# Layer 1 residual tile loads: prefetch of the first two tiles of each batch on the sync engine

A Trainium2 kernel in raw Bass, reviewed for correctness before it was run.

## The reference

~~~python
import numpy as np
import jax
import jax.numpy as jnp
def _softmax(x, axis=-1):
    return jax.nn.softmax(x, axis=axis)
def _gelu(x):
    return jax.nn.gelu(x, approximate=True)
def _silu(x):
    return jax.nn.silu(x)
def _sigmoid(x):
    return jax.nn.sigmoid(x)
def _layernorm(x, axis=-1, eps=1e-5):
    m = jnp.mean(x, axis=axis, keepdims=True)
    v = jnp.var(x, axis=axis, keepdims=True)
    return (x - m) / jnp.sqrt(v + eps)
def _scatter_add(tgt, idx, src, axis=0):
    return tgt.at[idx].add(src)
def _segment_sum(src, seg, n):
    return jax.ops.segment_sum(src, seg, n)
kernel_name = 'mk_conv_seq_d2_conv_nchw512_3c52a3'
def setup_inputs(seed: int = 0):
    np.random.seed(seed)
    _w = jnp.asarray
    def _rec_inputs():
        import jax
        import jax.numpy as jnp
        _gk = jax.random.key(seed)
        x = -0.0002928 + 1 * jax.random.normal(jax.random.fold_in(_gk, 1), (8, 512, 32, 32), jnp.float32)
        return x
    x = _rec_inputs()
    def _L0_conv_setup():
        import jax, jax.numpy as jnp
        import numpy as np
        GROUPS = 32
        def group_norm(x, scale, bias, groups=GROUPS, eps=1e-05):
            B, C, H, W = x.shape
            xf = x.astype(jnp.float32).reshape(B, groups, C // groups, H, W)
            mean = xf.mean(axis=(2, 3, 4), keepdims=True)
            var = xf.var(axis=(2, 3, 4), keepdims=True)
            xf = (xf - mean) * jax.lax.rsqrt(var + eps)
            xf = xf.reshape(B, C, H, W)
            return (xf * scale[None, :, None, None] + bias[None, :, None, None]).astype(x.dtype)
        key = jax.random.key(seed)
        ks = jax.random.split(key, 7)
        B, C, H, W = (8, 512, 32, 32)
        x = jax.random.normal(ks[0], (B, C, H, W), dtype=jnp.float32)
        gn_scale = jnp.ones((C,), jnp.float32)
        gn_bias = jnp.zeros((C,), jnp.float32)
        qkv_w = jax.random.normal(ks[1], (3 * C, C), jnp.float32) * (1.0 / np.sqrt(C))
        qkv_b = jnp.zeros((3 * C,), jnp.float32)
        proj_w = jax.random.normal(ks[2], (C, C), jnp.float32) * (1.0 / np.sqrt(C))
        proj_b = jnp.zeros((C,), jnp.float32)
        return {'x': x, 'gn_scale': gn_scale, 'gn_bias': gn_bias, 'qkv_w': qkv_w, 'qkv_b': qkv_b, 'proj_w': proj_w, 'proj_b': proj_b}
    _L0_conv_all = _L0_conv_setup()
    _L0_conv_in = {k: v for k, v in _L0_conv_all.items() if k in ('gn_scale', 'gn_bias', 'qkv_w', 'qkv_b', 'proj_w', 'proj_b', )}
    del _L0_conv_all
    def _L1_conv_setup():
        import jax, jax.numpy as jnp
        import numpy as np
        B, C, H, W = (2, 512, 64, 64)
        DQK = C // 8
        key = jax.random.key(seed)
        ks = jax.random.split(key, 8)
        s = 0.05
        return {'x': jax.random.normal(ks[0], (B, C, H, W), jnp.float32), 'Wq': jax.random.normal(ks[1], (DQK, C), jnp.float32) * s, 'bq': jax.random.normal(ks[2], (DQK,), jnp.float32) * s, 'Wk': jax.random.normal(ks[3], (DQK, C), jnp.float32) * s, 'bk': jax.random.normal(ks[4], (DQK,), jnp.float32) * s, 'Wv': jax.random.normal(ks[5], (C, C), jnp.float32) * s, 'bv': jax.random.normal(ks[6], (C,), jnp.float32) * s, 'gamma': jax.random.normal(ks[7], (1,), jnp.float32)}
    _L1_conv_all = _L1_conv_setup()
    _L1_conv_in = {k: v for k, v in _L1_conv_all.items() if k in ('Wq', 'bq', 'Wk', 'bk', 'Wv', 'bv', 'gamma', )}
    del _L1_conv_all
    return {
        "x": x,
        "L0_conv_gn_scale": _L0_conv_in["gn_scale"],
        "L0_conv_gn_bias": _L0_conv_in["gn_bias"],
        "L0_conv_qkv_w": _L0_conv_in["qkv_w"],
        "L0_conv_qkv_b": _L0_conv_in["qkv_b"],
        "L0_conv_proj_w": _L0_conv_in["proj_w"],
        "L0_conv_proj_b": _L0_conv_in["proj_b"],
        "L1_conv_Wq": _L1_conv_in["Wq"],
        "L1_conv_bq": _L1_conv_in["bq"],
        "L1_conv_Wk": _L1_conv_in["Wk"],
        "L1_conv_bk": _L1_conv_in["bk"],
        "L1_conv_Wv": _L1_conv_in["Wv"],
        "L1_conv_bv": _L1_conv_in["bv"],
        "L1_conv_gamma": _L1_conv_in["gamma"],
    }
def reference(x, L0_conv_gn_scale, L0_conv_gn_bias, L0_conv_qkv_w, L0_conv_qkv_b, L0_conv_proj_w, L0_conv_proj_b, L1_conv_Wq, L1_conv_bq, L1_conv_Wk, L1_conv_bk, L1_conv_Wv, L1_conv_bv, L1_conv_gamma):
    import jax
    import jax.numpy as jnp
    def _L0_conv_ref(x, gn_scale, gn_bias, qkv_w, qkv_b, proj_w, proj_b):
        import jax, jax.numpy as jnp
        import numpy as np
        GROUPS = 32
        def group_norm(x, scale, bias, groups=GROUPS, eps=1e-05):
            B, C, H, W = x.shape
            xf = x.astype(jnp.float32).reshape(B, groups, C // groups, H, W)
            mean = xf.mean(axis=(2, 3, 4), keepdims=True)
            var = xf.var(axis=(2, 3, 4), keepdims=True)
            xf = (xf - mean) * jax.lax.rsqrt(var + eps)
            xf = xf.reshape(B, C, H, W)
            return (xf * scale[None, :, None, None] + bias[None, :, None, None]).astype(x.dtype)
        B, C, H, W = x.shape
        num_heads = 8
        head_dim = C // num_heads
        N = H * W
        h = group_norm(x, gn_scale, gn_bias)
        hf = h.reshape(B, C, N)
        qkv = jnp.einsum('oc,bcn->bon', qkv_w, hf) + qkv_b[None, :, None]
        q, k, v = jnp.split(qkv, 3, axis=1)
        q = q.reshape(B, num_heads, head_dim, N)
        k = k.reshape(B, num_heads, head_dim, N)
        v = v.reshape(B, num_heads, head_dim, N)
        scale = 1.0 / np.sqrt(head_dim).astype(np.float32)
        attn = jnp.einsum('bhcn,bhcm->bhnm', q * scale, k)
        attn = jax.nn.softmax(attn, axis=-1)
        out = jnp.einsum('bhnm,bhcm->bhcn', attn, v)
        out = out.reshape(B, C, N)
        out = jnp.einsum('oc,bcn->bon', proj_w, out) + proj_b[None, :, None]
        return x + out.reshape(B, C, H, W)
    def _L1_conv_ref(x, Wq, bq, Wk, bk, Wv, bv, gamma):
        import jax, jax.numpy as jnp
        import numpy as np
        B, C, H, W = (2, 512, 64, 64)
        DQK = C // 8
        b, c, h, w = x.shape
        n = h * w
        xf = x.reshape(b, c, n)
        q = jnp.einsum('dc,bcn->bnd', Wq, xf) + bq
        k = jnp.einsum('dc,bcn->bdn', Wk, xf) + bk[:, None]
        scores = jnp.einsum('bnd,bdm->bnm', q, k)
        atten = jax.nn.softmax(scores, axis=-1)
        v = jnp.einsum('dc,bcn->bdn', Wv, xf) + bv[:, None]
        res = jnp.einsum('bcj,bij->bci', v, atten)
        out = res.reshape(b, c, h, w) * gamma + x
        return out
    def _gn(v, G=32, eps=1e-5):
        B_, C_, H_, W_ = v.shape
        g = v.reshape(B_, G, C_ // G, H_, W_)
        m = jnp.mean(g, axis=(2, 3, 4), keepdims=True)
        s = jnp.var(g, axis=(2, 3, 4), keepdims=True)
        return ((g - m) / jnp.sqrt(s + eps)).reshape(v.shape)
    def _ln_c(v, eps=1e-6):
        m = jnp.mean(v, axis=1, keepdims=True)
        s = jnp.var(v, axis=1, keepdims=True)
        return (v - m) / jnp.sqrt(s + eps)
    def _ln_t(v, eps=1e-5):
        m = jnp.mean(v, axis=-1, keepdims=True)
        s = jnp.var(v, axis=-1, keepdims=True)
        return (v - m) / jnp.sqrt(s + eps)
    def _to_tokens(v):
        B_, C_, H_, W_ = v.shape
        return v.reshape(B_, C_, H_ * W_).transpose(0, 2, 1)
    def _from_tokens(t, like):
        B_, C_, H_, W_ = like.shape
        return t.transpose(0, 2, 1).reshape(B_, C_, H_, W_)
    x = _L0_conv_ref(x, L0_conv_gn_scale, L0_conv_gn_bias, L0_conv_qkv_w, L0_conv_qkv_b, L0_conv_proj_w, L0_conv_proj_b)
    x = _L1_conv_ref(x, L1_conv_Wq, L1_conv_bq, L1_conv_Wk, L1_conv_bk, L1_conv_Wv, L1_conv_bv, L1_conv_gamma)
    return x
_drawn_inputs = setup_inputs
def setup_inputs(seed=0):
    import zlib
    import numpy as np
    out = dict(_drawn_inputs(seed))
    spreads = {'L0_conv_gn_scale': (1.0, 0.2),
     'L0_conv_gn_bias': (0.0, 0.1),
     'L0_conv_qkv_b': (0.0, 0.1),
     'L0_conv_proj_b': (0.0, 0.1)}
    factors = {'L1_conv_bq': 7.372, 'L1_conv_bk': 8.0, 'L1_conv_bv': 8.0}
    for name, (base, spread) in spreads.items():
        noise = np.random.default_rng([zlib.crc32(name.encode()), seed]).standard_normal(out[name].shape)
        drawn = base * np.exp(spread * noise) if base else spread * noise
        out[name] = jnp.asarray(drawn.astype(out[name].dtype))
    for name, factor in factors.items():
        out[name] = (out[name] * factor).astype(out[name].dtype)
    return out
~~~

## The kernel before

This version passed the check below.

Parts that the change does not touch are left out, as marked.

~~~python
from contextlib import ExitStack
import concourse.bass as bass
from concourse import mybir
F32 = mybir.dt.float32
F32R = mybir.dt.float32r
I32 = mybir.dt.int32
ALU = mybir.AluOpType
ACT = mybir.ActivationFunctionType
AX_X = mybir.AxisListType.X
P = 128
B, C, N = 8, 512, 1024
KC = C // P
BANK = 512
HALVES = N // BANK
HEADS, HD = 8, 64
PAIRS = HEADS // 2
QT = N // P
KT = N // P
UNIT = 4
UQ = UNIT * P // 2
GROUP = 16
DQK = 64
EPS = 1e-5
S_BANK, T_BANK, O_BANK = 0, 4, 6
QK_ITEMS = 2 * PAIRS * HALVES
V_ITEMS = N // P
PJ_ITEMS = KC * HALVES
STEPS = HEADS * QT
UNITS = STEPS // UNIT
def layer0(nc, x, w_qkv, w_proj, gn_scale, gn_bias, b_qk, b_v, b_proj, eye, x1_dram):
    q_dram = [nc.dram_tensor(f"q_{p}_scratch", (C, N), F32, kind="Internal").ap() for p in ("hi", "lo")]
    k_dram = [nc.dram_tensor(f"k_{p}_scratch", (C, N), F32, kind="Internal").ap() for p in ("hi", "lo")]
    v_dram = nc.dram_tensor("v_scratch", (HEADS, N, HD), F32, kind="Internal").ap()
    with ExitStack() as ctx:
        def sb(name, shape, dt=F32):
            return ctx.enter_context(nc.sbuf_tensor(name, shape, dt))
        def sem(name):
            return ctx.enter_context(nc.semaphore(name))
        ps = ctx.enter_context(nc.psum_tensor("ps0", [P, 8, BANK], F32))
# ... lines 40 to 96 left out
        o_chain = sem("o_chain")
        o_done = sem("o_done")
        o_moved = [sem(f"o_moved_{i}") for i in range(2)]
        xr_in = sem("xr_in")
# ... lines 101 to 112 left out
        SPLITS = KC + 1
# ... lines 114 to 120 left out
        NEWTON = 4
        GN_LINKS = 16 + 3 * NEWTON
        with nc.Block() as block:
            @block.sync
            def _(sp):
# ... lines 126 to 146 left out
                with sp.Fori(0, B) as b:
# ... lines 148 to 152 left out
                    for i in range(QK_ITEMS):
# ... lines 154 to 159 left out
                        if i in (1, 2):
                            if i == 1:
                                for slot in range(2):
                                    sp.wait_ge(v_stored[slot], v_count)
                            load_v(i - 1, i - 1)
                        if 5 <= i < 11:
                            if i == 5:
                                for slot in range(2):
                                    sp.wait_ge(qk_stored[slot], b * 16 * QK_ITEMS + 64)
                            load_stack(slice(0, HD), 0, i - 5)
                    for n in range(6):
                        load_stack(slice(HD, P), 1, n)
                    h_count = sp.to_reg(b * SPLITS + SPLITS)
                    qk_count = sp.to_reg(b * 16 * QK_ITEMS + 16 * QK_ITEMS)
                    for slot in range(2):
                        sp.wait_ge(qk_stored[slot], qk_count)
                    sp.wait_ge(h_lo_done, h_count)
                    load_x((b + 1) % B)
# ... lines 178 to 192 left out
            def _(pool):
                def move_unit(u, slot, head_pair, e, half):
                    if slot is not None:
                        pool.wait_ge(o_done, u + 1)
                    for part in range(2):
                        for c in range(2):
                            dst = ho[part][e * HD:(e + 1) * HD, bass.ds(head_pair, 1),
                                           half * BANK + c * UQ:half * BANK + (c + 1) * UQ]
                            src = o_stage[c * HD:(c + 1) * HD, slot, part:part + 1, :]
                            pool.dma_start(dst.bitcast(F32), src.bitcast(F32)).then_inc(o_moved[slot], 16)
                pool.wait_ge(w_hi_done, 1)
                nc.gpsimd.tensor_tensor(w_parts[1][2], w_raw[2], w_parts[0][2].bitcast(F32), ALU.subtract).then_inc(wv_lo_done, 1)
# ... lines 205 to 273 left out
            def _(dve):
# ... lines 275 to 364 left out
                def unit_out(u, par, wait_stage, k_stage):
# ... lines 366 to 372 left out
                    nc.vector.tensor_tensor(o_stage[:, par, 1, :], r_bc[:, par, :], o_stage[:, par, 0, :].bitcast(F32),
                                            ALU.subtract).then_inc(o_done, 1)
                def pair_steps(s0, u0, back, pair, first, last):
                    for i in range(2 * QT):
# ... lines 377 to 391 left out
                        if last:
# ... lines 393 to 395 left out
                            if i % UNIT != 0:
                                piece = i - i // UNIT - 1
                                if piece < 2 * KC:
                                    norm_stats(b_next, piece // 2, piece % 2)
                                else:
                                    norm_chain(b_next, piece - 2 * KC)
                    if last:
                        norm_chain(b_next, 4)
                def qk_lo(b, i):
                    tile = i // 2
# ... lines 406 to 435 left out
                with dve.Fori(0, B) as b:
                    b_next = b + 1
                    for i in range(V_ITEMS):
                        dve.wait_ge(qkv_ready, b * (QK_ITEMS + V_ITEMS) + i + 1)
# ... lines 440 to 442 left out
                    for i in range(QK_ITEMS - 1):
                        if i == QK_ITEMS - 2:
                            row_max(b * STEPS, 0)
                        qk_lo(b, i)
                    for slot in range(2):
                        dve.wait_ge(v_stored[slot], b * V_ITEMS * 8 + V_ITEMS * 8)
                    over_pairs(dve, b, pair_steps)
                    unit_out(b * UNITS + UNITS - 1, 1, True, (b * UNITS + UNITS - 2) * 32)
# ... lines 451 to 462 left out
            def _(pe):
                THREE = ((0, 0), (0, 1), (1, 0))
# ... lines 465 to 486 left out
                            last = nc.tensor.transpose(ps[:, T_BANK + j, k * P:(k + 1) * P],
                                                       pr[:, t % 2, (4 * j + k) * P:(4 * j + k + 1) * P], ident[:])
                        last.then_inc(t_ready, 1)
                def sums_across(par):
                    for j in range(2):
                        last = nc.tensor.transpose(ps[:, O_BANK + par, UQ + j * P:UQ + (j + 1) * P], r_rep[:, j, :], ident[:])
                    last.then_inc(pv_ready, 1)
                def values(par, e, k_tiles):
                    for k in k_tiles:
                        for c in range(2):
                            nc.tensor.matmul(ps[c * HD:(c + 1) * HD, O_BANK + par, 0:UQ], v_sb[:, e, k, :],
                                                    pt[:, par, k, c * UQ:(c + 1) * UQ], start=(k == 0), stop=(k == KT - 1))
                def project(k, items):
                    for j in items:
                        o, half = j // 2, j % 2
                        for n, (w, h) in enumerate(THREE):
                            last = nc.tensor.matmul(ps[:, j, :], wp[w][:, k, o * P:(o + 1) * P],
                                                    ho[h][:, k, half * BANK:(half + 1) * BANK],
                                                    start=(k == 0 and n == 0), stop=(k == KC - 1 and n == 2))
                        if k == KC - 1:
                            last.then_inc(pj_ready, 1)
                        elif j == PJ_ITEMS - 1:
                            last.then_inc(pj_read, 1)
                def pair_steps(s0, u0, back, pair, first, last):
                    for i in range(2 * QT):
                        if not (last and i == 2 * QT - 1):
                            j = i + 1
                            if not (first and j == 1):
                                pe.wait_ge(exp_done, s0 + i)
                            if j % QT == 0:
                                e = (j // QT) % 2
                                h = pair * 2 + j // QT
                                pe.wait_ge(qk_loaded[e], head_loads(s0, j // QT) * 96)
                            scores(s0 + j, (j // QT) % 2, j % QT)
                        if not (first and i < UNIT):
                            k = i // UNIT - 1
                            if i % UNIT == 0:
                                pe.wait_ge(t_act, s0 + i)
                                pe.wait_ge(v_loaded[(k // 2) % 2], head_loads(s0, k // 2) * 16)
                                if not (first and k < 2):
                                    pe.wait_ge(o_done, u0 + k - 1 if first else back + k + 1)
                            values(k % 2, (k // 2) % 2, range(2 * (i % UNIT), 2 * (i % UNIT) + 2))
                            if i % UNIT == UNIT - 1:
                                pe.wait_ge(rep_done, u0 + k + 1)
                                sums_across(k % 2)
                        if last and i == 2 * QT - 1:
                            for slot in range(2):
                                pe.wait_ge(o_moved[slot], (b * UNITS + 4) * 32)
                            pe.wait_ge(exp_done, s0 + i)
                            project(0, range(0, 2))
                        pe.wait_ge(exp_done, s0 + i + 1)
                        if not (first and i == 0):
                            pe.wait_ge(t_act, s0 + i)
                            pe.wait_ge(t_dve, s0 + i)
                        if first and i == 0:
                            pe.wait_ge(qk_lo_done, b * QK_ITEMS + 14)
                        transposes(i % QT)
                        if last and i == 2 * QT - 1:
                            project(0, range(2, 4))
                        if first and i == 0:
                            queries_keys(b, QK_ITEMS - 1)
                        if first and i == UNIT - 1:
                            pe.wait_ge(qk_lo_done, b * QK_ITEMS + 16)
                def head_loads(s0, d):
                    return (s0 + 2 * QT * (d // 2)) // (2 * QT) + 1
                pe.wait_ge(wv_lo_done, 1)
                with pe.Fori(0, B) as b:
                    for i in range(V_ITEMS):
                        if i >= 4:
                            pe.wait_ge(v_done, b * V_ITEMS + i - 3)
                        for k in range(KC):
                            if i == 0:
                                pe.wait_ge(h_lo_done, b * SPLITS + k + 1)
                            if i == V_ITEMS // 2 and k == KC - 1:
                                pe.wait_ge(h_lo_done, b * SPLITS + SPLITS)
                            for n, (h, w) in enumerate(THREE):
                                last = nc.tensor.matmul(ps[:, i % 4, :], ho[h][:, k, i * P:(i + 1) * P],
                                                        wq[w][:, k, 2 * C:3 * C],
                                                        start=(k == 0 and n == 0), stop=(k == KC - 1 and n == 2))
                        last.then_inc(qkv_ready, 1)
                    pe.wait_ge(w_lo_done, 2)
                    for i in range(QK_ITEMS - 1):
                        if i == QK_ITEMS - 2:
                            pe.wait_ge(qk_lo_done, b * QK_ITEMS + 10)
                            pe.wait_ge(qk_loaded[0], (b * PAIRS + 1) * 96)
                            scores(b * STEPS, 0, 0)
                        queries_keys(b, i)
                    pe.wait_ge(w_lo_done, 3)
                    pe.wait_ge(qk_lo_done, b * QK_ITEMS + 12)
                    over_pairs(pe, b, pair_steps)
                    pe.wait_ge(o_done, b * UNITS + UNITS - 2)
                    pe.wait_ge(t_act, b * STEPS + STEPS)
                    values(1, 1, range(KT // 2))
                    pe.wait_ge(t_dve, b * STEPS + STEPS)
                    values(1, 1, range(KT // 2, KT))
                    pe.wait_ge(rep_done, b * UNITS + UNITS)
                    sums_across(1)
                    project(0, range(4, 6))
                    for slot in range(2):
                        pe.wait_ge(o_moved[slot], (b * UNITS + 4 * 2) * 32)
                    project(1, range(0, 6))
                    pe.wait_ge(o_done, b * UNITS + UNITS)
                    project(0, range(6, 8))
                    project(1, range(6, 8))
                    for k in range(2, KC):
                        for slot in range(2):
                            pe.wait_ge(o_moved[slot], (b * UNITS + 4 * (k + 1)) * 32)
                        project(k, range(PJ_ITEMS))
                    pe.wait_ge(pj_done, b * PJ_ITEMS + 1)
def layer1(nc, x1_dram, w_qk, w_v, b_qk, b_v, gamma, eye, out):
    L1_STEPS, L1_UNITS = QT, QT // UNIT
    OUTS = L1_UNITS * KC
    LAST = L1_STEPS - 1
    SPLITS = ((0, 1), (2,), (3,), ())
    with ExitStack() as ctx:
        def sb(name, shape, dt=F32):
            return ctx.enter_context(nc.sbuf_tensor(name, shape, dt))
        def sem(name):
            return ctx.enter_context(nc.semaphore(name))
        ps = ctx.enter_context(nc.psum_tensor("ps1", [P, 8, BANK], F32))
        wqk = [sb(f"wqk_{p}", [P, KC, P], F32R) for p in ("hi", "lo")]
        wv = [sb(f"wv_{p}", [P, KC, C], F32R) for p in ("hi", "lo")]
        x_sb = sb("x_sb", [P, 2, N])
        xs = [sb(f"xs_{p}", [P, KC, N], F32R) for p in ("hi", "lo")]
        q_lo = sb("q_lo", [DQK, N], F32R)
        q_st = sb("l1_q_st", [P, N], F32R)
        k_hh = sb("l1_k_hh", [P, N], F32R)
        k_ll = sb("l1_k_ll", [P, N], F32R)
        vt = [sb(f"vt_{p}", [P, KT, C], F32R) for p in ("hi", "lo")]
        v_tmp = sb("v_tmp", [P, 3, BANK])
        pt = [sb(f"l1_pt_{p}", [P, 2, KT, UNIT * P], F32R) for p in ("hi", "lo")]
        pr = sb("l1_pr", [P, 2, N])
        x_res = sb("x_res", [P, 2, BANK])
        o_sb = sb("o_sb", [P, 2, BANK])
        r_rep = sb("l1_r_rep", [P, UNIT, P])
        r_bc = sb("l1_r_bc", [P, 2, BANK])
        ident = sb("l1_ident", [P, P])
        bv_row = sb("l1_bv_row", [P, C])
        par = sb("l1_par", [P, 2])
        neg_max = sb("l1_neg_max", [P, 4])
        row_sum = sb("l1_row_sum", [P, 2, UNIT])
        r_inv = sb("l1_r_inv", [P, UNIT])
        bqk_sb, gamma_sb = par[:, 0:1], par[:, 1:2]
        raw_qk = v_tmp[:].rearrange("p a n -> p (a n)")[:, 0:KC * P].rearrange("p (k o) -> p k o", k=KC)
        first_x = pt[1][:, 1, :, :].bitcast(F32).rearrange("p t q -> p (t q)").rearrange("p (k n) -> p k n", k=KC)
        raw_v = pr[:].rearrange("p a n -> p (a n)").rearrange("p (k o) -> p k o", k=KC)
        consts_in = sem("l1_consts_in")
        wqk_in = sem("wqk_in")
        wv_in = sem("wv_in")
        first_x_in = [sem(f"first_x_in_{k}") for k in range(KC)]
        x_in = [sem(f"l1_x_in_{i}") for i in range(2)]
        w_hi_done = sem("l1_w_hi_done")
        setup_done = sem("l1_setup_done")
        x_hi_done = sem("x_hi_done")
        x_lo_done = sem("x_lo_done")
        qk_ready = sem("qk_ready")
        v_ready = sem("v_ready")
        qk_hi_done = sem("l1_qk_hi_done")
        qk_lo_done = sem("l1_qk_lo_done")
        stacked = sem("stacked")
        v_tmp_done = sem("v_tmp_done")
        v_hi_done = sem("v_hi_done")
        v_lo_done = sem("v_lo_done")
        s_ready = sem("l1_s_ready")
        max_done = sem("l1_max_done")
        exp_done = sem("l1_exp_done")
        t_ready = sem("l1_t_ready")
        t_hi = sem("t_hi")
        t_lo = sem("t_lo")
        inv_done = sem("l1_inv_done")
        rep_done = sem("l1_rep_done")
        bc_ready = sem("bc_ready")
        bc_done = sem("l1_bc_done")
        pv_ready = sem("l1_pv_ready")
        o_scaled = sem("o_scaled")
        o_done = sem("l1_o_done")
        res_in = [sem(f"res_in_{i}") for i in range(2)]
        out_stored = [sem(f"out_stored_{i}") for i in range(2)]
        with nc.Block() as block:
            @block.sync
            def _(sp):
                def load_x(b, k):
                    sp.dma_start(x_sb[:, k % 2, :], x1_dram[b, k * P:(k + 1) * P, :]).then_inc(x_in[k % 2], 16)
                def load_res(b, j):
                    half, c = j // KC, j % KC
                    sp.dma_start(x_res[:, j % 2, :], x1_dram[b, c * P:(c + 1) * P, half * BANK:(half + 1) * BANK]
                                 ).then_inc(res_in[j % 2], 16)
                sp.dma_start(raw_qk, w_qk.rearrange("(k p) o -> p k o", p=P)).then_inc(wqk_in, 16)
                for k in range(KC):
                    sp.dma_start(first_x[:, k, :], x1_dram[0, k * P:(k + 1) * P, :]).then_inc(first_x_in[k], 16)
                sp.dma_start(bqk_sb, b_qk).then_inc(consts_in, 16)
                sp.dma_start(gamma_sb, gamma.broadcast_to([P, 1])).then_inc(consts_in, 16)
                sp.dma_start(bv_row[:], b_v.broadcast_to([P, C])).then_inc(consts_in, 16)
                sp.dma_start(ident[:], eye).then_inc(consts_in, 16)
                sp.dma_start(raw_v, w_v.rearrange("(k p) o -> p k o", p=P)).then_inc(wv_in, 16)
                with sp.Fori(0, B) as b:
                    b_next = (b + 1) % B
                    for k in range(2):
                        sp.wait_ge(x_lo_done, b * KC + k + 3)
                        load_x(b_next, k)
                    for half in range(HALVES):
                        cols = slice(half * BANK, (half + 1) * BANK)
                        sp.wait_ge(qk_lo_done, b * 2 + half + 1)
                        for dst, src in ((q_st[DQK:P, cols], q_lo[:, cols]), (k_hh[0:DQK, cols], k_hh[DQK:P, cols]),
                                         (k_ll[0:DQK, cols], k_ll[DQK:P, cols])):
                            sp.dma_start(dst.bitcast(F32), src.bitcast(F32)).then_inc(stacked, 16)
                    for j in range(OUTS):
                        if j in (2, 3):
                            sp.wait_ge(x_lo_done, b * KC + KC + j - 1)
                            load_x(b_next, j)
                        if j >= 2:
                            sp.wait_ge(o_done, b * OUTS + j - 1)
                        load_res(b, j)
                    stored = sp.to_reg(b * OUTS * 8 + OUTS * 8)
                    for slot in range(2):
                        sp.wait_ge(out_stored[slot], stored)
            @block.gpsimd
            def _(pool):
                with pool.Fori(0, B) as b:
                    for j in range(OUTS):
                        half, c = j // KC, j % KC
                        pool.wait_ge(o_done, b * OUTS + j + 1)
                        pool.dma_start(out[b, c * P:(c + 1) * P, half * BANK:(half + 1) * BANK],
                                       o_sb[:, j % 2, :]).then_inc(out_stored[j % 2], 16)
                for slot in range(2):
                    pool.wait_ge(out_stored[slot], B * OUTS * 8)
            @block.scalar
            def _(act):
                def split_hi(b_next, k):
                    act.wait_ge(x_in[k % 2], (b_next - 1) * 32 + (k // 2) * 16 + 16)
                    nc.scalar.activation(xs[0][:, k, :], x_sb[:, k % 2, :], ACT.Copy).then_inc(x_hi_done, 1)
                def v_hi(b, i):
                    act.wait_ge(v_tmp_done, b * V_ITEMS + i + 1)
                    nc.scalar.activation(vt[0][:, i, :], v_tmp[:, i % 3, :], ACT.Copy).then_inc(v_hi_done, 1)
                def exp(b, t):
                    act.wait_ge(max_done, b * L1_STEPS + t + 1)
                    nc.scalar.activation(pr[:, t % 2, :],
                                         ps[:, S_BANK + 2 * (t % 2):S_BANK + 2 * (t % 2) + 2, :].rearrange("p a n -> p (a n)"),
                                         ACT.Exp, bias=neg_max[:, t % 4:t % 4 + 1], scale=1.0,
                                         accum_out=row_sum[:, t // UNIT, t % UNIT:t % UNIT + 1]).then_inc(exp_done, 1)
                def probs_hi(b, t):
                    for j in range(2):
                        act.wait_ge(t_ready, b * 2 * L1_STEPS + 2 * t + j + 1)
                        nc.scalar.activation(pt[0][:, t // UNIT, 4 * j:4 * j + 4, (t % UNIT) * P:(t % UNIT + 1) * P],
                                             ps[:, T_BANK + j, :].rearrange("p (k q) -> p k q", k=4), ACT.Copy).then_inc(t_hi, 1)
                def bc_copy(b, unit):
                    act.wait_ge(bc_ready, b * L1_UNITS + unit + 1)
                    nc.scalar.activation(r_bc[:, unit, :], ps[:, T_BANK, :], ACT.Copy).then_inc(bc_done, 1)
                act.wait_ge(wqk_in, 16)
                nc.scalar.activation(wqk[0][:], raw_qk, ACT.Copy).then_inc(w_hi_done, 1)
                for k in range(KC):
                    act.wait_ge(first_x_in[k], 16)
                    nc.scalar.activation(xs[0][:, k, :], first_x[:, k, :], ACT.Copy).then_inc(x_hi_done, 1)
                act.wait_ge(wv_in, 16)
                nc.scalar.activation(wv[0][:], raw_v, ACT.Copy).then_inc(w_hi_done, 1)
                act.wait_ge(consts_in, 64)
                with act.Fori(0, B) as b:
                    for half in range(HALVES):
                        act.wait_ge(qk_ready, b * HALVES + half + 1)
                        for dst, rows in ((q_st, slice(0, DQK)), (k_hh, slice(DQK, P))):
                            nc.scalar.activation(dst[rows, half * BANK:(half + 1) * BANK], ps[rows, half, :], ACT.Identity,
                                                 bias=bqk_sb[rows, :], scale=1.0).then_inc(qk_hi_done, 1)
                    v_hi(b, 0)
                    v_hi(b, 1)
                    v_hi(b, 2)
                    exp(b, 0)
                    for t in range(UNIT):
                        probs_hi(b, t)
                        v_hi(b, t + 3)
                        exp(b, t + 1)
                    v_hi(b, V_ITEMS - 1)
                    bc_copy(b, 0)
                    for t in range(UNIT, L1_STEPS):
                        if t < LAST:
                            exp(b, t + 1)
                        for k in SPLITS[t - UNIT]:
                            split_hi(b + 1, k)
                        probs_hi(b, t)
                    bc_copy(b, 1)
            @block.vector
            def _(dve):
                def split_lo(b, k):
                    dve.wait_ge(x_hi_done, b * KC + k + 1)
                    nc.vector.tensor_tensor(xs[1][:, k, :], x_sb[:, k % 2, :], xs[0][:, k, :].bitcast(F32),
                                            ALU.subtract).then_inc(x_lo_done, 1)
                def v_biased(b, i):
                    dve.wait_ge(v_ready, b * V_ITEMS + i + 1)
                    if i >= 3:
                        dve.wait_ge(v_lo_done, b * V_ITEMS + i - 2)
                    nc.vector.tensor_tensor(v_tmp[:, i % 3, :], ps[:, O_BANK + i % 2, :], bv_row[:],
                                            ALU.add).then_inc(v_tmp_done, 1)
                def v_lo(b, i):
                    dve.wait_ge(v_hi_done, b * V_ITEMS + i + 1)
                    nc.vector.tensor_tensor(vt[1][:, i, :], v_tmp[:, i % 3, :], vt[0][:, i, :].bitcast(F32),
                                            ALU.subtract).then_inc(v_lo_done, 1)
                def row_max(b, t):
                    dve.wait_ge(s_ready, b * L1_STEPS + t + 1)
                    nc.vector.tensor_reduce(neg_max[:, t % 4:t % 4 + 1],
                                            ps[:, S_BANK + 2 * (t % 2):S_BANK + 2 * (t % 2) + 2, :].rearrange("p a n -> p (a n)"),
                                            AX_X, ALU.max, negate=True).then_inc(max_done, 1)
                def probs_lo(b, t):
                    for j in range(2):
                        dve.wait_ge(t_hi, b * 2 * L1_STEPS + 2 * t + j + 1)
                        dst = (slice(None), t // UNIT, slice(4 * j, 4 * j + 4), slice((t % UNIT) * P, (t % UNIT + 1) * P))
                        nc.vector.tensor_tensor(pt[1][dst], ps[:, T_BANK + j, :].rearrange("p (k q) -> p k q", k=4),
                                                pt[0][dst].bitcast(F32), ALU.subtract).then_inc(t_lo, 1)
                def inverse_sums(b, unit):
                    dve.wait_ge(exp_done, b * L1_STEPS + (unit + 1) * UNIT)
                    nc.vector.reciprocal(r_inv[:], row_sum[:, unit, :]).then_inc(inv_done, 1)
                    dve.wait_ge(inv_done, b * L1_UNITS + unit + 1)
                    nc.vector.tensor_copy(r_rep[:], r_inv[:].unsqueeze(2).broadcast_to([P, UNIT, P])).then_inc(rep_done, 1)
                def output(b, j):
                    if j % KC == 0:
                        dve.wait_ge(bc_done, b * L1_UNITS + j // KC + 1)
                    dve.wait_ge(pv_ready, b * OUTS + j + 1)
                    if j >= 2:
                        dve.wait_ge(out_stored[j % 2], b * OUTS * 8 + (j // 2) * 16)
                    else:
                        dve.wait_ge(res_in[j], b * OUTS * 8 + 16)
                    nc.vector.tensor_tensor(o_sb[:, j % 2, :], ps[:, O_BANK + j % 2, :], r_bc[:, j // KC, :],
                                            ALU.mult).then_inc(o_scaled, 1)
                    if j >= 2:
                        dve.wait_ge(res_in[j % 2], b * OUTS * 8 + (j // 2) * 16 + 16)
                    dve.wait_ge(o_scaled, b * OUTS + j + 1)
                    nc.vector.scalar_tensor_tensor(o_sb[:, j % 2, :], o_sb[:, j % 2, :], gamma_sb, x_res[:, j % 2, :],
                                                   ALU.mult, ALU.add).then_inc(o_done, 1)
                dve.wait_ge(w_hi_done, 1)
                nc.vector.tensor_tensor(wqk[1][:], raw_qk, wqk[0][:].bitcast(F32), ALU.subtract).then_inc(setup_done, 1)
                for k in range(KC):
                    dve.wait_ge(x_hi_done, k + 1)
                    nc.vector.tensor_tensor(xs[1][:, k, :], first_x[:, k, :], xs[0][:, k, :].bitcast(F32),
                                            ALU.subtract).then_inc(x_lo_done, 1)
                dve.wait_ge(w_hi_done, 2)
                nc.vector.tensor_tensor(wv[1][:], raw_v, wv[0][:].bitcast(F32), ALU.subtract).then_inc(setup_done, 1)
                dve.wait_ge(consts_in, 64)
                dve.wait_ge(setup_done, 2)
                with dve.Fori(0, B) as b:
                    for half in range(HALVES):
                        cols = slice(half * BANK, (half + 1) * BANK)
                        for n, (dst, hi, rows) in enumerate(((q_lo, q_st, slice(0, DQK)), (k_ll, k_hh, slice(DQK, P)))):
                            dve.wait_ge(qk_hi_done, b * 2 * HALVES + 2 * half + n + 1)
                            last = nc.vector.scalar_tensor_tensor(dst[rows, cols], ps[rows, half, :], bqk_sb[rows, :],
                                                                  hi[rows, cols].bitcast(F32), ALU.add, ALU.subtract)
                        last.then_inc(qk_lo_done, 1)
                    v_biased(b, 0)
                    v_biased(b, 1)
                    v_lo(b, 0)
                    v_biased(b, 2)
                    v_lo(b, 1)
                    row_max(b, 0)
                    v_lo(b, 2)
                    for t in range(UNIT):
                        v_biased(b, t + 3)
                        if t == 0:
                            row_max(b, 1)
                        probs_lo(b, t)
                        if t == UNIT - 1:
                            inverse_sums(b, 0)
                        v_lo(b, t + 3)
                        if t < UNIT - 1:
                            row_max(b, t + 2)
                    v_biased(b, V_ITEMS - 1)
                    v_lo(b, V_ITEMS - 1)
                    row_max(b, UNIT + 1)
                    for t in range(UNIT, L1_STEPS):
                        if UNIT < t < LAST:
                            row_max(b, t + 1)
                        for k in SPLITS[t - UNIT]:
                            split_lo(b + 1, k)
                        if t < LAST:
                            output(b, t - UNIT)
                        probs_lo(b, t)
                    inverse_sums(b, 1)
                    for j in range(KC - 1, OUTS):
                        output(b, j)
            @block.tensor
            def _(pe):
                THREE = ((0, 0), (0, 1), (1, 0))
                def queries_keys(b, half):
                    for k in range(KC):
                        for n, (w, h) in enumerate(THREE):
                            last = nc.tensor.matmul(ps[:, half, :], wqk[w][:, k, :], xs[h][:, k, half * BANK:(half + 1) * BANK],
                                                    start=(k == 0 and n == 0), stop=(k == KC - 1 and n == 2))
                    last.then_inc(qk_ready, 1)
                def values(b, i):
                    if i >= 2:
                        pe.wait_ge(v_tmp_done, b * V_ITEMS + i - 1)
                    for k in range(KC):
                        for n, (h, w) in enumerate(THREE):
                            last = nc.tensor.matmul(ps[:, O_BANK + i % 2, :], xs[h][:, k, i * P:(i + 1) * P], wv[w][:, k, :],
                                                    start=(k == 0 and n == 0), stop=(k == KC - 1 and n == 2))
                    last.then_inc(v_ready, 1)
                def scores(b, t):
                    if t >= 2:
                        pe.wait_ge(exp_done, b * L1_STEPS + t - 1)
                    for half in range(HALVES):
                        for n, k_parts in enumerate((k_hh, k_ll)):
                            last = nc.tensor.matmul(ps[:, S_BANK + 2 * (t % 2) + half, :], q_st[:, t * P:(t + 1) * P],
                                                    k_parts[:, half * BANK:(half + 1) * BANK], start=(n == 0), stop=(n == 1))
                    last.then_inc(s_ready, 1)
                def transposes(b, t):
                    pe.wait_ge(exp_done, b * L1_STEPS + t + 1)
                    if t == UNIT:
                        pe.wait_ge(bc_done, b * L1_UNITS + 1)
                    for j in range(2):
                        if t > 0:
                            pe.wait_ge(t_lo, b * 2 * L1_STEPS + 2 * (t - 1) + j + 1)
                        for k in range(4):
                            last = nc.tensor.transpose(ps[:, T_BANK + j, k * P:(k + 1) * P],
                                                       pr[:, t % 2, (4 * j + k) * P:(4 * j + k + 1) * P], ident[:])
                        last.then_inc(t_ready, 1)
                def sums_across(b, unit):
# ... lines 899 to 903 left out
                def outputs(b, j, k_tiles):
                    unit, c = j // KC, j % KC
                    if k_tiles[0] == 0:
# ... lines 907 to 910 left out
                        if j >= 2:
                            pe.wait_ge(o_scaled, b * OUTS + j - 1)
                    for k in k_tiles:
                        if j == 0 and k == KT - 1:
# ... lines 915 to 921 left out
                with pe.Fori(0, B) as b:
# ... lines 923 to 951 left out
                    sums_across(b, 1)
                    for j in range(KC, OUTS):
                        outputs(b, j, range(KT))
                    pe.wait_ge(o_scaled, b * OUTS + OUTS - 1)
def build(nc, arrays):
    def dram_in(name):
        return nc.dram_tensor(name, arrays[name].shape, F32, kind="ExternalInput").ap()
    t = {name: dram_in(name) for name in arrays}
    out = nc.dram_tensor("out", (B, C, N), F32, kind="ExternalOutput").ap()
    x1 = nc.dram_tensor("x1_scratch", (B, C, N), F32, kind="Internal").ap()
# ... lines 962 to 992 left out
~~~

## The change

The first two residual tiles of a batch depend only on `x1_dram` and on a free slot in `x_res`, so they need not queue behind the stacking DMAs of their own trip. The change loads them for batch 0 ahead of the loop. It loads those of the next batch at the end of each trip, each as soon as the matching `out_stored` wait frees its slot. The in-loop loads then start at `j = 2`, and a final wait drains the wrapped prefetch of the last trip.

~~~diff
--- before.py
+++ after.py
@@ -678,8 +678,10 @@
                 sp.dma_start(gamma_sb, gamma.broadcast_to([P, 1])).then_inc(consts_in, 16)
                 sp.dma_start(bv_row[:], b_v.broadcast_to([P, C])).then_inc(consts_in, 16)
                 sp.dma_start(ident[:], eye).then_inc(consts_in, 16)
                 sp.dma_start(raw_v, w_v.rearrange("(k p) o -> p k o", p=P)).then_inc(wv_in, 16)
+                for j in range(2):
+                    load_res(0, j)
                 with sp.Fori(0, B) as b:
                     b_next = (b + 1) % B
                     for k in range(2):
                         sp.wait_ge(x_lo_done, b * KC + k + 3)
@@ -689,18 +691,20 @@
                         sp.wait_ge(qk_lo_done, b * 2 + half + 1)
                         for dst, src in ((q_st[DQK:P, cols], q_lo[:, cols]), (k_hh[0:DQK, cols], k_hh[DQK:P, cols]),
                                          (k_ll[0:DQK, cols], k_ll[DQK:P, cols])):
                             sp.dma_start(dst.bitcast(F32), src.bitcast(F32)).then_inc(stacked, 16)
-                    for j in range(OUTS):
+                    for j in range(2, OUTS):
                         if j in (2, 3):
                             sp.wait_ge(x_lo_done, b * KC + KC + j - 1)
                             load_x(b_next, j)
-                        if j >= 2:
-                            sp.wait_ge(o_done, b * OUTS + j - 1)
+                        sp.wait_ge(o_done, b * OUTS + j - 1)
                         load_res(b, j)
                     stored = sp.to_reg(b * OUTS * 8 + OUTS * 8)
                     for slot in range(2):
                         sp.wait_ge(out_stored[slot], stored)
+                        load_res(b_next, slot)
+                for slot in range(2):
+                    sp.wait_ge(res_in[slot], B * OUTS * 8 + 16)
             @block.gpsimd
             def _(pool):
                 with pool.Fori(0, B) as b:
                     for j in range(OUTS):
~~~

## The check

The check is the build for the chip, then a run in the instruction-level simulator with its race detector on. The run must end, and the outputs must be finite and agree with the reference within bounds. The ways it can end:

A. it passes
B. a data race: two accesses to the same memory (SBUF, PSUM or DRAM) that nothing orders, a PSUM bank conflict among them
C. a semaphore race: a wait that different increments can meet, or an increment or clear that is not ordered with a wait and can change what the wait sees
D. deadlock or hang: instructions wait on each other for ever, whether the build finds the cycle, the simulator stops, or the run times out
E. NaN or inf turns up in an output or on the way
F. wrong values: finite, but they differ from the reference by more than the check allows
G. a read of memory that was never written or still holds another tile's data, or an access out of bounds
H. the build refuses the kernel: no space, an operand or instruction that the hardware rules do not allow, or a check of the builder such as low-precision accumulation
I. the chip stops the program with an error

## The review, before the run

The change touches only the sync engine's program in `layer1`. The objects at stake are `x_res`, `res_in[0..1]` and, indirectly, `o_sb`.

**`o_sb` reuse across batches (least trusted).** For `j < 2`, `output` does not wait on `out_stored`. It waits on `dve.wait_ge(res_in[j], b * OUTS * 8 + 16)` and then overwrites `o_sb[:, j % 2, :]`, which pool may still be storing from the previous batch. The only direct guard is that the residual load was issued after sync saw the store finish.

A prefetch issued too early would break this. Here `load_res(b_next, slot)` directly follows `sp.wait_ge(out_stored[slot], stored)` for the same slot, with `stored = b*64 + 64`. Slot 0's load follows the store of `j = 6`, and slot 1's follows the store of `j = 7`. The guard holds for each slot.

In trip 0 there is no earlier store, so the preloads need none.

**`x_res` overwrite.** The last reader of slot 0 is the `scalar_tensor_tensor` of `j = 6`, and of slot 1 that of `j = 7`. Each raises `o_done`, pool waits for it, stores, and raises `out_stored`. Sync waits on that before the prefetch. Inside the trip, load `j` still waits `o_done >= b*8 + j - 1`, which is the consumer of `j - 2`. Dropping `if j >= 2` is harmless because the range now starts at 2.

**`res_in` counts.** Each slot gets 16 before the loop. Each trip then adds three loads (48) and one prefetch (16), so 64 per trip.
- At trip `b`, the wait for `j = 0, 1` is `64b + 16`, which is met by the prefetch.
- The waits for `j = 2, 4, 6` (or 3, 5, 7) are `64b + 32`, `+48` and `+64`, in load order.
- The final total is 16 + 8·64 = 528, and the drain waits for `B * OUTS * 8 + 16 = 528`.

**Semaphore ambiguity.** No two loads of one slot are in flight together. Load `j` follows `o_done` of `j - 2`, and that consumer had waited for its own load. The prefetch follows `out_stored`, hence the consumer of 6 or 7, which had seen `64b + 64`. Partial increments of a later DMA therefore cannot meet an earlier wait.

**Ordering lost by issuing earlier.** A load in trip `b` used to carry sync's knowledge of `qk_lo_done >= 2b + 2` and the `x_lo_done` waits. DVE reaches `row_max(b, 0)` before any `output`. Its `s_ready` comes from scores that read the stacked halves, and the DMAs for those are issued after the same sync waits. That order reaches DVE anyway. PE's wait on `stacked` lies in a left-out part, but the previous version needed it too.

**Deadlock.** The prefetch does not block sync. The next wait at `j = 2` needs `x_lo_done = 4b + 5`, which DVE reaches in `split_lo(b + 1, 0)` before `output(b, 0)`. The order of sync's waits against `load_x` 2 and 3 is unchanged.

**Preload before the loop.** `x_res` is a tensor of its own. The aliases `raw_qk`, `first_x` and `raw_v` lie in `v_tmp`, `pt[1]` and `pr`. The source `x1_dram[0]` is already read at that point by the `first_x` loads, so ordering after layer 0 is the same requirement as before. Reuse of layer 0's SBUF at this earlier moment relies on the boundary between the two blocks, as do the other opening DMAs.

**Bounds and last trip.** `b_next = (b + 1) % B` wraps to 0 on the last trip. The load is legal, nobody reads its result, and it is drained after the loop. `load_x` already uses the same index expression.

**Build resources.** No buffer or semaphore is added. Two register-addressed DMAs leave the loop body and two enter it. `stored` stays live a little longer.

**Numerics.** Values and operations are unchanged. Every tile gets the same rows and columns as before.

Chances: A 94%, B 2%, C 1%, D 0.5%, E 0.3%, F 0.7%, G 0.5%, H 0.8%, I 0.2%.

Forecast: A.

## The result

The version passed the check.

## An earlier try

An earlier version of this change failed with a semaphore race:

~~~text
SemaphoreRace: The program ends on core 0 but no engine of the core is ordered after these semaphore increments. Wait for each on core 0 before the program ends (a plain Pool drain also waits for Pool's own DMAs):
  semaphore $182 res_in_0: SP (I-4061) (incremented it to 528)
  semaphore $183 res_in_1: SP (I-4063) (incremented it to 528)
~~~

From that version to this one:

~~~diff
--- before.py
+++ after.py
@@ -696,18 +696,20 @@
                         if j in (2, 3):
                             sp.wait_ge(x_lo_done, b * KC + KC + j - 1)
                             load_x(b_next, j)
                         sp.wait_ge(o_done, b * OUTS + j - 1)
                         load_res(b, j)
                     stored = sp.to_reg(b * OUTS * 8 + OUTS * 8)
                     for slot in range(2):
                         sp.wait_ge(out_stored[slot], stored)
                         load_res(b_next, slot)
+                for slot in range(2):
+                    sp.wait_ge(res_in[slot], B * OUTS * 8 + 16)
             @block.gpsimd
             def _(pool):
                 with pool.Fori(0, B) as b:
                     for j in range(OUTS):
                         half, c = j // KC, j % KC
                         pool.wait_ge(o_done, b * OUTS + j + 1)
                         pool.dma_start(out[b, c * P:(c + 1) * P, half * BANK:(half + 1) * BANK],
                                        o_sb[:, j % 2, :]).then_inc(out_stored[j % 2], 16)
                 for slot in range(2):
~~~

## Which parts matter

Each of these was run through the same check:

- the change without its part at lines 682 to 682 (from `with sp.Fori(0, B) as b:`) of the kernel before: deadlocked ("DeadlockException: Deadlock detected! / simulate(): machine quiescent with 17 timeline(s) still parked — deadlock: /   core 0 I-4274: parked on DeviceAcquire { device: Engine { engine: Activation, component: WAIT_STAGE }, role: OTHER, parts: DeviceParts { mask: 65535, mode: 0 } }")
- the change without its part at lines 697 to 698 (from `if j >= 2:`) of the kernel before: passed the check
- the change without its part at lines 703 to 703 (from `@block.gpsimd`) of the kernel before: deadlocked ("DeadlockException: Deadlock detected! / simulate(): machine quiescent with 17 timeline(s) still parked — deadlock: /   core 0 I-4272: parked on DeviceAcquire { device: Engine { engine: Activation, component: WAIT_STAGE }, role: OTHER, parts: DeviceParts { mask: 65535, mode: 0 } }")

## Why

The change moves two of the eight residual loads of a trip. The loads for `j = 0, 1` of batch 0 now stand before the loop, and those of each later batch stand at the end of the trip before it. It holds because the counts on `res_in` still fit every wait, and because each load moved to the end of a trip still follows the `out_stored` wait of its own slot.

**Counts.** `load_res(0, j)` before the loop gives each slot 16. Each trip adds three loads per slot from `for j in range(2, OUTS)` and one from `load_res(b_next, slot)`, which is 64. In `output`, `j < 2` waits for `64b + 16`, and the later three items of a slot wait for `64b + 32`, `64b + 48` and `64b + 64`. The loads come in that order.

Two runs show that both halves of the prefetch are needed.
- Without the loads before the loop, the check deadlocked. In trip 0, sync's `sp.wait_ge(o_done, b * OUTS + j - 1)` at `j = 2` needs `o_done` at 1 and stands before the first load into slot 0. DVE's `dve.wait_ge(res_in[j], b * OUTS * 8 + 16)` needs 16 and stands before the first `o_done` increment. Each waits for the other.
- Without the end-of-trip load and the final wait, it also deadlocked. Trip 0 gets 16 + 48 = 64 per slot, enough for its own waits. In trip 1, DVE needs 80 for `j = 0`. Sync needs `o_done` at 9 before its next load into slot 0, and DVE raises that only after its own wait.

Both messages name a parked Activation instruction, so the two engines in each cycle come from counting, not from the message.

**The last prefetch.** In the last trip `b_next` wraps to 0 and two loads are issued that no later trip consumes. The earlier try had no wait for them. It failed with a `SemaphoreRace` on `res_in_0` and `res_in_1`, each "incremented it to 528". That is 16 + 8 · 64, so the tool's figure confirms the count. `sp.wait_ge(res_in[slot], B * OUTS * 8 + 16)` waits for exactly 528 and cures it.

The wrapped `load_x` needs no such wait. `split_hi(b + 1, k)` consumes it within the same trip, through `act.wait_ge(x_in[k % 2], ...)`.

**`o_sb` and `x_res` across trips.** For `j < 2`, `output` overwrites `o_sb` without waiting on `out_stored`. Its direct guard is that sync had seen the store finish before issuing the load. `load_res(b_next, slot)` follows `sp.wait_ge(out_stored[slot], stored)` of the same slot, with `stored = 64b + 64`, all four stores of that slot. The store comes after the `o_done` of `j = 6` or `7`, the last reader of that `x_res` slot. Loading ahead of that wait would let the load overwrite `x_res` before the consumer of `j = 6` or `7` is known to have read it, since sync's last wait in the `j` loop covers `o_done` only up to `j = 5` (not run). For `o_sb` another order may remain: the next trip's stacking DMAs come after the same wait, though PE's wait on `stacked` lies in a left-out part.

**One load in flight per slot.** Load `j` follows the `o_done` of `j - 2`, whose consumer had waited for its own load. The prefetch follows the consumer that waited for `64b + 64`. So a later load's partial increments cannot meet an earlier wait.

**The `if j >= 2` test.** The run that kept it passed, as it must: the range starts at 2, so the test is always true.

**Not settled.** Leaving `range(OUTS)` in place beside the prefetch was not run. No run removed the `out_stored` guard alone. No time for either version is shown, so nothing shows whether the prefetch gains any.

## On a chip

The simulator pass does not show that the prefetch saves time on a chip. The Trainium skill's page "DMA: Bandwidth & Descriptors" puts the roughly fixed cost of a DMA near 2 µs and advises issuing early and waiting late, but nothing shown measures this kernel. The same page warns that two DMAs in flight on one semaphore can meet a wait early; by the code's order each `res_in` slot has only one load in flight.

## The review in hindsight

The forecast was right. The deciding step was the count under `res_in`: 16 before the loop, 64 per trip, and "16 + 8·64 = 528" against a final wait for 528. The earlier try's message names the same 528. The two deadlocked runs show that both the preload and the end-of-trip load are needed to fill those counts.

The step on `o_sb` was also sound. It saw that `j < 2` has no wait on `out_stored` of its own, and it checked that the prefetch of each slot follows the store of that slot.

One flaw is real. The review called the wrapped load legal and "drained after the loop", as though the drain were tidiness. It did not say that the check refuses a program that ends with a DMA's increment no engine is ordered after. It compared `b_next` with the index expression of `load_x`, but not the consumers: `load_x`'s wrapped tile is waited for by `split_hi` in the same trip, while the wrapped residual tile would have been waited for only in a trip that does not exist. That comparison shows from the code why this prefetch, unlike `load_x`, needs a drain.

## What to carry to other kernels

When a load moves to the end of the trip before its use, count the semaphore anew from three sources: before the loop, inside a trip, and the final surplus. A missing preload or a missing tail load starved the consumer's wait and deadlocked here. For the load left over after the last trip, check that some engine is ordered after the full total; without that the check reported a `SemaphoreRace` at program end here. Before moving the load, also look for waits that lean on it for a second guarantee, as `output` for `j < 2` has no `out_stored` wait of its own and takes that order through `res_in`.
